# A change to a kernel

A Trainium2 kernel in raw Bass. Each change is traced through the code before it is run; then its result is given, and at the end why.

## The inputs

From the reference program:

~~~python
kernel_name = 'mk_gps_d1_gnn_r32_6e814c'
~~~

The reference program's inputs, by name, type and shape:

~~~text
x: float32 [3125, 256]
src: int32 [50000]
dst: int32 [50000]
L0_gnn_W: float32 [8, 256, 256]
L0_gnn_att_src: float32 [8, 256]
L0_gnn_att_dst: float32 [8, 256]
L0_gnn_bias_gat: float32 [8, 256]
L0_gnn_gate_weights: float32 [8]
L0_gnn_ln_gamma: float32 [256]
L0_gnn_ln_beta: float32 [256]
L0_gnn_Wo: float32 [256, 256]
L0_gnn_bo: float32 [256]
L0_mix_w_norm1: float32 [256]
L0_mix_w_qkv: float32 [256, 768]
L0_mix_w_out: float32 [256, 256]
L0_mix_b_out: float32 [256]
L0_mix_w_norm2: float32 [256]
L0_ffn_gate_w: float32 [256, 16]
L0_ffn_gate_b: float32 [16]
L0_ffn_w1: float32 [16, 256, 512]
L0_ffn_b1: float32 [16, 512]
L0_ffn_w2: float32 [16, 512, 256]
L0_ffn_b2: float32 [16, 256]
L0_ffn_gamma: float32 [256]
L0_ffn_beta: float32 [256]
~~~

## The kernel

This version passes the check below. Parts that the changes do not touch are left out, as marked.

~~~python
from contextlib import ExitStack
import concourse.bass as bass
from concourse import mybir
P = 128
N, D, H = 3125, 256, 8
KD = D // P
NT = -(-N // P)
NP = NT * P
LAST = N - (NT - 1) * P
NE = 50000
CHUNKS = -(-NE // P)
DW = P // H
WINDOWS = -(-N // DW)
STEPS = CHUNKS + WINDOWS - 1
G, HG = 16, 8
GROUPS = -(-STEPS // G)
SJ = -(-(GROUPS * G) // P)
SP_ = SJ * P
ONE, AS = D, D + 1
# ... lines 20 to 27 left out
HD = D // QH
E, F, FK = 16, 512, 512 // P
TILES = (2 * N + E * (P - 1)) // P
SLOTS = TILES * P
PART = NP + P
REC = 2 * E + 4
LN_EPS, RMS_EPS, ATT_EPS = 1e-5, 1e-6, 1e-6
F32 = mybir.dt.float32
I32, U32 = mybir.dt.int32, mybir.dt.uint32
ALU = mybir.AluOpType
ACT = mybir.ActivationFunctionType
AX = mybir.AxisListType
ds = bass.ds
class Count:
    def __init__(self, sem, n=1, base=0):
        self.sem, self.n, self.base = sem, n, base
# ... lines 44 to 49 left out
def wait(eng, count, t, k=None):
    v = count.at(t, k)
    if not isinstance(v, int) or v > 0:
        eng.wait_ge(count.sem, v)
def pipeline(eng, n, stages, U=2, extra=2, between=None):
    L = max(lag for lag, _ in stages)
    start = L + extra
    turns = (n - start) // U
    for tau in range(start):
        for lag, stage in stages:
            if 0 <= tau - lag < n:
                t = tau - lag
                stage(t, t % U, t // U)
    if between:
        between()
    with eng.Fori(0, turns) as i:
        for u in range(U):
            for lag, stage in stages:
                t = start + u - lag
                stage(i * U + t, t % U, i + t // U)
    for tau in range(start + turns * U, n + L):
        for lag, stage in stages:
            if 0 <= tau - lag < n:
                t = tau - lag
                stage(t, t % U, t // U)
def tile(T, t, lo, hi):
    return T[:, t, lo:hi] if isinstance(t, int) else T[:, ds(t, 1), lo:hi].rearrange("p t f -> p (t f)")
def col(T, t, n=1):
# ... lines 78 to 80 left out
def at_row(ap):
    return bass.IndirectOffsetOnAxis(ap=ap, axis=0)
class Line:
    def __init__(self, sem):
        self.sem, self.n = sem, 0
    def on(self, eng):
        self.eng = eng
        return self
    def do(self, ins):
        ins.then_inc(self.sem, 1)
        self.n += 1
        self.eng.wait_ge(self.sem, self.n)
class Loads:
    def __init__(self, sem):
        self.sem, self.n = sem, 0
    def expect(self, n):
        self.n += n
    def wait(self, eng, but=0):
        eng.wait_ge(self.sem, 16 * (self.n - but))
def build(nc, a, out):
    with ExitStack() as top:
        def dram(name, shape, dt=F32):
            return nc.dram_tensor(name, shape, dt, kind="Internal").ap()
        def sb(name, shape, dt=F32, ctx=top):
            return ctx.enter_context(nc.sbuf_tensor(name, shape, dt))
        def ps(ctx, name, shape=(P, 512)):
            return ctx.enter_context(nc.psum_tensor(name, list(shape), F32))
        def sem(name):
            return top.enter_context(nc.semaphore(name))
# ... lines 110 to 118 stand in the diff
        o += 16 + SJ
        tile_win, dst_no = cst[:, o:o + 2 * NT].rearrange("p (j t) -> p j t", t=NT), cst[:, o + 2 * NT:o + 2 * NT + 1]
        o += 2 * NT + 1
        same_step = cst[:, o:o + HG * H].rearrange("p (s h) -> p s h", h=H)
        o += HG * H
        from_end, part_row = cst[:, o:o + E], cst[:, o + E:o + 2 * E]
        o += 2 * E
# ... lines 126 to 136 stand in the diff
        node_ctx = ExitStack()
        xna = sb("xna", [P, NT, RW], ctx=node_ctx)
        ad = sb("ad", [P, NT, H], ctx=node_ctx)
        kvd = sb("kvd", [P, KD, P + 4], ctx=node_ctx)
        gw = sb("gw", [P, H], ctx=node_ctx)
        WoT = sb("WoT", [P, KD, D], ctx=node_ctx)
        gwb = sb("gwb", [P, D], ctx=node_ctx)
        bob = sb("bob", [P, D], ctx=node_ctx)
        ms = sb("ms", [P, NT], ctx=node_ctx)
        v_chain = Line(sem("v_chain"))
        consts = Loads(sem("consts_loaded"))
        moves = Loads(sem("sp_moved"))
# ... lines 149 to 159 left out
        with ExitStack() as ctx:
# ... lines 161 to 215 left out
            with nc.Block() as block:
                @block.sync
                def _(sp):
                    sp.dma_start(cst[:, :], a["cst"][:, :]).then_inc(consts.sem, 16)
                    sp.dma_start(end_i[:, :], a["chunk_end"][:, :]).then_inc(consts.sem, 16)
                    sp.dma_start(ends[:, 2, :], a["chunk_no"][:, :]).then_inc(consts.sem, 16)
                    sp.dma_start(srcT[:, :], a["src_T"][:, :]).then_inc(consts.sem, 16)
                    consts.wait(sp)
# ... lines 224 to 229 left out
                    def store(t, c, r):
# ... lines 231 to 234 left out
                        sp.dma_start(row(node_rows, t), tile(xna, t, 0, RW)).then_inc(moves.sem, 16)
# ... lines 236 to 246 left out
                def _(pool):
                    pool.memset(xna[:, :, AS + H:RW], 0.0)
                    pool.memset(xna[:, :, ONE:ONE + 1], 1.0).then_inc(ones_in, 1)
                    pool.wait_ge(rows_ready, 1)
                    for j in range(SJ):
                        pool.indirect_dma_start(gsd[:, j, :], None, a["dst_chunk"][:, :], at_row(rowc[:, 0, j:j + 1])).then_inc(s_gsd, 16)
                    pool.wait_ge(s_gsd, 16 * SJ)
                    with nc.allow_non_contiguous_dma(reason="a word of each step"):
                        pool.dma_start(step_chunk[0, :].rearrange("(p j) -> p j", j=SJ), rowc[:, 0, :].bitcast(I32)).then_inc(s_chunk_row, 16)
                        pool.dma_start(step_chunk[1, :].rearrange("(p j) -> p j", j=SJ), gsd[:, :, P + 1]).then_inc(s_chunk_row, 16)
                    pool.wait_ge(s_chunk_row, 32)
                    pool.dma_start(chunk_row[:, :, :], step_chunk.rearrange("(o i) n -> o i n", o=1)).then_inc(s_chunk_row, 16)
                @block.scalar
                def _(act):
# ... lines 261 to 303 left out
                def _(pe):
# ... lines 305 to 347 left out
                    def kv(t, c, r):
                        wait(pe, qk_sb, t)
                        wait(pe, v_sb, t)
                        first, last = isinstance(t, int) and t == 0, isinstance(t, int) and t == NT - 1
# ... lines 352 to 368 left out
                def _(dve):
# ... lines 370 to 500 left out
        with ExitStack() as ctx:
# ... lines 502 to 515 left out
            after = sb("after", [P, P], ctx=ctx)
# ... lines 517 to 547 left out
            on = sb("on", [P, D], ctx=ctx)
# ... lines 549 to 582 left out
            with nc.Block() as block:
                @block.gpsimd
                def _(pool):
                    for j in range(SJ):
                        pool.indirect_dma_start(gad[:, j, :], None, ad_rows.rearrange("(w d) h -> w (d h)", d=DW), at_row(rowc[:, 1, j:j + 1])).then_inc(s_gad, 16)
                    def landed(k):
                        pool.wait_ge(s_rows[k % len(s_rows)], 16 * (k // len(s_rows) + 1))
                        pool.sem_inc(fetched, 1)
                    for k in range(CHUNKS):
                        if k >= len(s_rows):
                            landed(k - len(s_rows))
                        if k >= FLY:
                            steps = pool.value_load(free_at[0:1, k:k + 1], min_val=1, max_val=(GROUPS + AHEAD) * G + 1)
                            pool.wait_ge(prod.sem, steps)
                            pool.sem_inc(s_gate, 1)
                        pool.indirect_dma_start(rows[:, k % RING, :], None, node_rows[:, :], at_row(srcT[:, k:k + 1])).then_inc(s_rows[k % len(s_rows)], 16)
                    for k in range(CHUNKS - len(s_rows), CHUNKS):
                        landed(k)
                @block.vector
                def _(dve):
# ... lines 603 to 726 left out
                    for j in range(2):
                        s = slice(j * 4 * P, min((j + 1) * 4 * P, SP_))
                        before = mall[:, 4 * P - 1:4 * P] if j else -BIG
                        ins = dve.tensor_tensor_scan(mall[:, s], resetT[:, s], (pM, pX)[j][:, 0:s.stop - s.start], before, ALU.add, ALU.max)
# ... lines 731 to 734 left out
                    for i in (1, 0):
                        wait(dve, md_ps, 2 - i)
                        for j in range(2):
                            n = slice(j * 4, min((j + 1) * 4, SJ))
                            ins = dve.tensor_copy(mdT[:, n, :, i, :], pO[2 - 2 * i + j][:, 0:(n.stop - n.start) * P].rearrange("p (j d h) -> p j d h", d=DW, h=H))
                        ins.then_inc(md_sb.sem, 1)
                @block.scalar
                def _(act):
                    def copy_as(g):
# ... lines 744 to 749 left out
                        for s in range(G):
                            ins = act.activation(asb[:, g % V2, s, :], rows[:, ds(at[s], 1), AS:AS + H].rearrange("p c h -> p (c h)"), ACT.Copy)
# ... lines 752 to 805 left out
                def _(pe):
# ... lines 807 to 906 left out
                def _(sp):
                    sp.dma_start(bg[:, :, :], a["bias_gat"].partition_broadcast(P)).then_inc(consts.sem, 16)
                    sp.dma_start(WoT[:, :, :], a["WoT"].rearrange("(k p) n -> p k n", p=P)).then_inc(consts.sem, 16)
                    sp.dma_start(gam[:, 0, :], a["ln_gamma"][:, :]).then_inc(consts.sem, 16)
                    sp.dma_start(gam[:, 1, :], a["ln_beta"][:, :]).then_inc(consts.sem, 16)
                    sp.dma_start(bob[:, :], a["bo"].partition_broadcast(P)).then_inc(consts.sem, 16)
                    sp.dma_start(wo[:, :, :], a["mix_w_out"].rearrange("(k p) n -> p k n", p=P)).then_inc(consts.sem, 16)
                    sp.dma_start(mbo[:, :], a["mix_b_out"].partition_broadcast(1)).then_inc(consts.sem, 16)
# ... lines 915 to 918 left out
                    sp.wait_ge(s_gad, 16 * SJ)
                    sp.dma_start(ad_step.rearrange("(j p) n -> p j n", p=P), gad[:, :, :]).then_inc(moves.sem, 16)
                    moves.wait(sp, 1)
                    sp.dma_start(adsd[:, :, :], ad_step.rearrange("(g s) (d h) -> (s d) g h", s=HG, h=H)).then_inc(moves.sem, 16)
# ... lines 923 to 925 left out
                    def store(i):
                        def stage(g):
                            k = 2 * g + i
                            for q in range(PARTS):
                                wait(sp, acced, g, i * HG + (q + 1) * HP)
# ... lines 931 to 949 left out
                    sp.dma_start(md_rows.rearrange("(j p d) m -> p j (d m)", p=P, d=DW), mdT.rearrange("p j d i h -> p j (d i h)")).then_inc(moves.sem, 16)
                    for c in range(V3):
                        sp.wait_ge(s_agg[c], PARTS * 16 * len(range(c, 2 * GROUPS, V3)))
                    moves.wait(sp)
# ... lines 954 to 957 left out
        with ExitStack() as ctx:
            mdw = sb("mdw", [P, 2, DW * 2 * H], ctx=ctx)
# ... lines 960 to 962 left out
            consts.expect(1)
            mdg = sb("mdg", [P, NT, 2, H], ctx=ctx)
            es = sb("es", [P, 4, NT, H], ctx=ctx)
# ... lines 966 to 971 stand in the diff
            betb = sb("betb", [P, D], ctx=ctx)
            gtw = sb("gtw", [P, KD, E], ctx=ctx)
# ... lines 974 to 980 left out
            pick = sb("pick", [P, 2, REC], ctx=ctx)
            prod2 = sb("prod2", [P, 2, 2, E], ctx=ctx)
            slot_x = sb("slot_x", [P, 2, 2], U32, ctx)
            ysc = sb("ysc", [P, 2, D], ctx=ctx)
            res = sb("res", [P, 2, D], ctx=ctx)
            st = sb("st", [P, 2, 2, 8], ctx=ctx)
            nT = sb("nT", [P, 2, KD, P], ctx=ctx)
            yt = sb("yt", [P, 2, D], ctx=ctx)
# ... lines 989 to 995 stand in the diff
            nT_ps, nT_sb, g_ps, yT_ps, yT_sb = (Count(sem(n)) for n in ("nT_ps", "nT_sb", "g_ps", "yT_ps", "yT_sb"))
            s_scat = [sem(f"s_scat{c}") for c in range(2)]
# ... lines 998 to 1000 left out
            picked, rank_ps, placed, pick_kept, y_moved = Count(sem("picked"), 10), Count(sem("rank_ps")), Count(sem("placed"), 5), Count(sem("pick_kept")), Count(sem("y_moved"))
            lg_ps, lg_in, xg_in, xo_in, y_kept = (Count(sem(n)) for n in ("lg_ps", "lg_in", "xg_in", "xo_in", "y_kept"))
            def norm_counts(name):
# ... lines 1004 to 1009 stand in the diff
                    sp.dma_start(wn2[:, :], a["mix_w_norm2"].partition_broadcast(P)).then_inc(consts.sem, 16)
                    sp.wait_ge(s_mdw, 32)
                    sp.dma_start(md_win.rearrange("(j p d) m -> p j (d m)", p=P, d=DW), mdw[:, :, :]).then_inc(moves.sem, 16)
                    moves.expect(1)
                    moves.wait(sp)
                    sp.dma_start(mdg[:, :, :, :], md_win[0:NP, :].rearrange("(t p) (i h) -> p t i h", p=P, h=H)).then_inc(moves.sem, 16)
                    moves.expect(1)
                    for k in range(KD):
                        sp.dma_start(W[:, k, :, :], a["W"][:, k * P:(k + 1) * P, :].rearrange("h p d -> p h d")).then_inc(consts.sem, 16)
# ... lines 1019 to 1024 stand in the diff
                    def load_x(t, c, r):
                        wait(sp, x_sum, t - 2)
                        sp.dma_start(xt[:, c, :], row(a["x"], t)).then_inc(s_xt[c], 16)
# ... lines 1028 to 1037 stand in the diff
                        wait(pool, agg_in, t - 2)
                        pool.sem_inc(s_gate, 1)
# ... lines 1040 to 1042 left out
                        pool.indirect_dma_start(AG[:, c, :, :].rearrange("p h f -> p (h f)"), None,
                                                agg_rows.rearrange("s (d h) f -> (s d) (h f)", h=H), at_row(lr[:, c:c + 1])).then_inc(s_AG[c], 16)
# ... lines 1045 to 1048 left out
                    def with_x(t, c, r):
                        if isinstance(t, int) and t == 0:
                            consts.wait(pool)
# ... lines 1052 to 1061 left out
                    def with_beta(t, c, r):
                        wait(pool, y_sum, t)
                        if not isinstance(r, int) or r > 0:
                            pool.wait_ge(s_xo[c], r * 16)
                        pool.tensor_tensor(xo[:, c, :], tile(x2, t, 0, D), betb[:, :], ALU.add).then_inc(xo_in.sem, 1)
                    def scatter(t, c, r):
# ... lines 1068 to 1079 stand in the diff
                    act.wait_ge(al_in, 1)
                    act.activation(es[:, 2:4, :, :], es[:, 2:4, :, :], ACT.Exp).then_inc(al_ex, 1)
                    act.wait_ge(al_done, 1)
                    def scaled(t, c, r):
                        if isinstance(t, int) and t == 0:
# ... lines 1085 to 1090 left out
                    def own_rows(t, c, r):
# ... lines 1092 to 1094 left out
                        for h in range(H):
                            ins = act.activation(own[:, c, h, :], tile(xna, t, 0, D), ACT.Copy, scale=al[:, 1, t, h:h + 1] if isinstance(t, int) else al[:, 1, ds(t, 1), h:h + 1].rearrange("p t h -> p (t h)"))
                        ins.then_inc(own_in.sem, 1)
                    def copy_a(t, c, r):
# ... lines 1099 to 1119 left out
                    def move_y(t, c, r):
                        wait(act, y_kept, t)
                        if not isinstance(r, int) or r > 0:
                            act.wait_ge(s_scat[c], r * 32)
                        act.sem_inc(s_gate, 1)
                        act.activation(ysc[:, c, :], tile(y_all, t, 0, D), ACT.Copy).then_inc(y_moved.sem, 1)
                    def keep_pick(t, c, r):
                        wait(act, placed, t)
# ... lines 1128 to 1133 stand in the diff
                    def turn_a(t, c, r):
                        wait(pe, agg_in, t)
# ... lines 1136 to 1165 left out
                    def turn_y(t, c, r):
                        wait(pe, y_out, t)
                        wait(pe, lg_in, t - 1)
                        wait(pe, placed, t - 3, 2)
# ... lines 1170 to 1172 left out
                    def rank(t, c, r):
                        wait(pe, picked, t)
                        wait(pe, lg_in, t + 1 if isinstance(t, int) and t == NT - 2 else t)
                        wait(pe, placed, t - 1, 2)
# ... lines 1177 to 1186 left out
                def _(dve):
                    def neighbours(lo, hi):
                        def stage(t, c, r):
                            if lo == 0:
                                dve.wait_ge(s_AG[c], (r + 1) * 16)
                                wait(dve, own_in, t)
                            for h in range(lo, hi):
                                ins = dve.scalar_tensor_tensor(out=own[:, c, h, :], in0=AG[:, c, h, :], scalar=al[:, 0, t, h:h + 1] if isinstance(t, int) else al[:, 0, ds(t, 1), h:h + 1].rearrange("p t h -> p (t h)"),
                                                               in1=own[:, c, h, :], op0=ALU.mult, op1=ALU.add)
                            if hi == H:
                                ins.then_inc(agg_in.sem, 1)
                        return stage
                    def copy_a(t, c, r):
# ... lines 1200 to 1203 left out
                    def residual(t, c, r):
# ... lines 1205 to 1208 left out
                    def node_out(t, c, r):
# ... lines 1210 to 1213 left out
                    def stats(i, counts):
                        def stage(t, c, r):
                            wait(dve, counts[0], t)
                            dve.sem_inc(s_gate, 1)
                            dve.bn_stats(st[:, c, i, 0:6], source(i, t, c)).then_inc(counts[1].sem, 1)
                        return stage
                    def moments(i, counts):
                        def stage(t, c, r):
                            wait(dve, counts[1], t, 1)
                            dve.sem_inc(s_gate, 1)
                            dve.bn_aggr(st[:, c, i, 6:8], st[:, c, i, 0:6]).then_inc(counts[1].sem, 1)
                        return stage
                    def inverse(i, counts):
                        def stage(t, c, r):
                            wait(dve, counts[2], t)
                            dve.reciprocal(st[:, c, i, 7:8], st[:, c, i, 7:8]).then_inc(counts[3].sem, 1)
                        return stage
                    def normalise(i, counts):
                        def stage(t, c, r):
                            wait(dve, counts[3], t)
                            if i:
                                wait(dve, yT_ps, t - 2)
                                wait(dve, y_kept, t - 2)
                            dve.tensor_scalar(yt[:, c, :] if i else res[:, c, :], source(i, t, c), st[:, c, i, 6:7], st[:, c, i, 7:8],
                                              ALU.subtract, ALU.mult).then_inc(counts[4].sem, 1)
                        return stage
                    def logits(t, c, r):
# ... lines 1241 to 1243 left out
                    def top(i):
                        def stage(t, c, r):
# ... lines 1246 to 1248 left out
                            if i == 0:
                                wait(dve, lg_in, t)
                                wait(dve, pick_kept, t - 2)
                            wait(dve, picked, t, i)
                            if step == 0:
                                ins = dve.tensor_reduce(value(k), lgt[:, c, k, :], AX.X, ALU.max)
                            elif step == 1:
                                ins = dve.scalar_tensor_tensor(out=tk[:, c, 0, :], in0=lgt[:, c, k, :], scalar=value(k), in1=from_end, op0=ALU.is_equal, op1=ALU.mult)
                            elif step == 2:
                                ins = dve.tensor_reduce(last[:, c, k:k + 1], tk[:, c, 0, :], AX.X, ALU.max)
                            elif step == 3:
                                ins = dve.tensor_scalar(one_hot(k), from_end, last[:, c, k:k + 1], None, ALU.is_equal)
                            elif k == 0:
                                ins = dve.scalar_tensor_tensor(out=lgt[:, c, 1, :], in0=one_hot(0), scalar=-3e38, in1=lgt[:, c, 0, :], op0=ALU.mult, op1=ALU.add)
                            else:
                                wait(dve, rank_ps, t - 1)
                                ins = dve.tensor_tensor(both[:, c, :], one_hot(0), one_hot(1), ALU.add)
                            ins.then_inc(picked.sem, 1)
                        return stage
                    def place(i):
                        def stage(t, c, r):
                            wait(dve, placed, t, i)
                            if i == 0:
                                wait(dve, rank_ps, t)
                                wait(dve, placed, t - 1)
                                ins = dve.tensor_tensor(tk[:, c, 1, :], pY[:, D + E:D + 2 * E], used[:, :], ALU.add)
                            elif i == 1:
                                ins = dve.tensor_tensor(used[:, :], pY[:, D + 2 * E:D + 3 * E], used[:, :], ALU.add)
                            elif i == 2:
                                ins = dve.tensor_tensor(prod2[:, c, :, :], tk[:, c, 1, :].unsqueeze(1).to_broadcast([P, 2, E]),
                                                        pick[:, c, 0:2 * E].rearrange("p (k e) -> p k e", k=2), ALU.mult)
                            elif i == 3:
                                ins = dve.tensor_reduce(pick[:, c, 2 * E:2 * E + 2], prod2[:, c, :, :], AX.X, ALU.add)
# ... lines 1282 to 1288 stand in the diff
                    line.do(dve.tensor_copy(used[:, :], part_row))
                    dve.wait_ge(rms_in, 1)
# ... lines 1291 to 1293 left out
                    moves.wait(dve)
# ... lines 1295 to 1300 left out
                    line.do(dve.reciprocal(es[:, 1, :, :], es[:, 0, :, :]))
                    line.do(dve.tensor_tensor(es[:, 1, :, :], es[:, 1, :, :], gw[:, :].unsqueeze(1).to_broadcast([P, NT, H]), ALU.mult))
# ... lines 1303 to 1368 stand in the diff
                    line.do(dve.tensor_scalar(ti[:, :], te[:, 0, :], float(P - 1), None, ALU.add))
                    line.do(dve.tensor_scalar(ti[:, :], ti[:, :], 7, None, ALU.arith_shift_right))
                    line.do(dve.tensor_copy(te[:, 0, :], ti[:, :]))
                    line.do(dve.tensor_tensor_scan(te[:, 1, :], ones[:, 0:E], te[:, 0, :], 0.0, ALU.mult, ALU.add))
# ... lines 1373 to 1379 stand in the diff
                    line.do(dve.tensor_scalar(expert_of[:, :], tv[:, 0, :], float(E - 1), None, ALU.min))
                    line.do(dve.tensor_tensor(tv[:, 1, :], jn[:, :], tv[:, 1, :], ALU.subtract))
                    line.do(dve.tensor_scalar(tv[:, 2, :], tv[:, 0, :], float(E), float(P), ALU.is_lt, ALU.mult))
# ... lines 1383 to 1402 stand in the diff
            xe = sb("xe", [P, S3, D], ctx=ctx)
            xeT = sb("xeT", [P, 2, KD, P], ctx=ctx)
            w1e = sb("w1e", [P, S3, KD, F], ctx=ctx)
            hT = sb("hT", [P, 2, FK, P], ctx=ctx)
# ... lines 1407 to 1420 left out
            def of_expert(T, e, k):
                return T[:, ds(e, 1), k, :].rearrange("p e n -> p (e n)")
            VU = 4
            flat_w1 = w1e[:, :, :, :].rearrange("p c k f -> p (c k f)")
            g = flat_w1[:, 0:VU * 2 * D].rearrange("p (u k f) -> p u k f", k=2, f=D)
            xb = sb("xb", [P, 2, D], ctx=ctx)
            v = flat_w1[:, VU * 2 * D:VU * 3 * D].rearrange("p (u f) -> p u f", f=D)
            o = sb("o", [P, 2, D], ctx=ctx)
# ... lines 1429 to 1435 stand in the diff
            def turn_of(c, r):
                return r * (VU // 2) + c // 2
# ... lines 1438 to 1447 stand in the diff
                            sp.wait_ge(s_w[(e - 1) % WS], 32 * ((e - 1) // WS + 1))
                            sp.sem_inc(w_ready, 1)
                    sp.wait_ge(s_w[(E - 1) % WS], 32 * ((E - 1) // WS + 1))
                    sp.sem_inc(w_ready, 1)
                    sp.dma_start(gb[:, :], a["ffn_gamma"].partition_broadcast(P)).then_inc(consts.sem, 16)
# ... lines 1453 to 1461 left out
                @block.scalar
                def _(act):
                    def load(j, c, r):
                        wait(act, xeT_ps, j - S3)
# ... lines 1466 to 1471 stand in the diff
                        act.sem_inc(s_gate, 1)
                        for f in range(FK):
                            ins = act.activation(hT[:, c % 2, f, :], pH[c % 2][:, f * P:(f + 1) * P], ACT.Relu,
                                                 bias=b1[:, ds(e, 1), f:f + 1].rearrange("p e f -> p (e f)"))
                        ins.then_inc(he_sb.sem, 1)
                    pipeline(act, TILES, [(0, load), (2, relu)], U, S3)
                    def std(t, c, r):
                        wait(act, v_mom, t)
                        act.activation(sf[:, c, 7:8], sf[:, c, 7:8], ACT.Sqrt, bias=eps[:, 0:1]).then_inc(v_sd.sem, 1)
                    pipeline(act, NT, [(0, std)], VU, VU)
                @block.tensor
                def _(pe):
# ... lines 1484 to 1507 left out
                def _(dve):
# ... lines 1509 to 1512 left out
                    def take_w1(j, c, r):
                        e = expert(dve, j)
                        dve.wait_ge(w_ready, e + 1)
                        wait(dve, he_ps, j - S3)
                        dve.sem_inc(s_gate, 1)
# ... lines 1518 to 1524 stand in the diff
                            dve.wait_ge(s_ye[c % 2], nth(c, r, 2) * 16)
                        dve.sem_inc(s_gate, 1)
                        dve.tensor_tensor(ye[:, c % 2, :], pY[c % 2][:, 0:D], b2[:, ds(e, 1), :].rearrange("p e n -> p (e n)"), ALU.add).then_inc(ye_sb.sem, 1)
                    pipeline(dve, TILES, [(1, copy_x), (0, take_w1), (3, add_b2)], U, S3)
                    consts.wait(dve)
                    def add_expert(k):
                        def stage(t, c, r):
                            if k == 0:
                                dve.wait_ge(s_g[c], (r + 1) * 32)
# ... lines 1534 to 1538 left out
                    def stats(t, c, r):
                        wait(dve, v_in, t)
                        dve.sem_inc(s_gate, 1)
                        dve.bn_stats(sf[:, c, 0:6], v[:, c, :]).then_inc(v_mom.sem, 1)
                    def moments(t, c, r):
                        wait(dve, v_mom, t, 1)
                        dve.sem_inc(s_gate, 1)
                        dve.bn_aggr(sf[:, c, 6:8], sf[:, c, 0:6]).then_inc(v_mom.sem, 1)
                    def inverse(t, c, r):
                        wait(dve, v_sd, t)
                        dve.reciprocal(sf[:, c, 7:8], sf[:, c, 7:8]).then_inc(v_inv.sem, 1)
# ... lines 1550 to 1561 left out
                def _(pool):
                    def store(j, c, r):
                        wait(pool, ye_sb, j)
                        pool.sem_inc(s_gate, 1)
                        pool.dma_start(row(ys_rows, j), ye[:, c % 2, :]).then_inc(s_ye[c % 2], 16)
                    pipeline(pool, TILES, [(0, store)], U, S3)
                    for c in range(2):
# ... lines 1569 to 1577 stand in the diff
    p = np.arange(P)
    same_step = (p[:, None] // DW == np.arange(HG)[None, :]).repeat(H, axis=1)
    same_window = p[:, None] % (P // DW) == p[None, :] // DW
    window_in_tile = (np.arange(2)[None, :, None] * P + p[:, None, None]) // (P // DW) == np.arange(NT)[None, None, :]
    window_in_tile = window_in_tile.reshape(P, 2 * NT)
# ... lines 1583 to 1589 stand in the diff
    g = {k: np.asarray(v) for k, v in inputs.items()}
    x = np.zeros((NP, D), g["x"].dtype)
    x[:N] = g["x"]
    src = np.zeros((CHUNKS * P,), g["src"].dtype)
    dst = np.full((CHUNKS * P,), DST_PAD, g["dst"].dtype)
# ... lines 1595 to 1605 left out
    a["tile_no"] = np.arange(TILES, dtype=np.float32).reshape(1, -1)
# ... lines 1607 to 1619 left out
~~~

## The check

Each version is built for the chip and then run in the instruction-level simulator with its race detector on. The run must end, and the outputs must be finite and agree with the reference within bounds. A version can fail by a data race, a semaphore race, a deadlock, NaN or inf, wrong values, a read of memory that it has not written, or a refusal by the build. The simulator fills memory that was never written with NaN and refuses most reads of bytes that still belong to an earlier tile.

## Change 1, to the kernel above

~~~diff
--- before.py
+++ after.py
@@ -110,9 +110,9 @@
         node_rows = dram("node_rows", (NP, RW))
         ad_rows = dram("ad_rows", (NP, H))
         x2_rows = dram("x2_rows", (NP, D))
-        xs_rows, ys_rows = dram("xs_rows", (E * PART, D)), dram("ys_rows", (SLOTS, D))
+        xs_rows, ys_rows = dram("xs_rows", (E * PART + 2 * P, D)), dram("ys_rows", (SLOTS, D))
         agg_rows = dram("agg_rows", (GROUPS * G, P, D))
-        cst = sb("cst", [P, 4 * P + 16 + SJ + 2 * NT + 1 + HG * H + 2 * E + 2 * P + G + 1])
+        cst = sb("cst", [P, 4 * P + 16 + SJ + 2 * NT + 1 + HG * H + 2 * E + 2 * P + G + 4])
         ident, tri, ones, same_win = (cst[:, i * P:(i + 1) * P] for i in range(4))
         o = 4 * P
         iota16, step_no = cst[:, o:o + 16], cst[:, o + 16:o + 16 + SJ]
@@ -126,11 +126,16 @@
         minus, same_head = cst[:, o:o + P], cst[:, o + P:o + 2 * P]
         o += 2 * P
         own_step, slot_code = cst[:, o:o + G], cst[:, o + G:o + G + 1]
+        is_node, spare_row = cst[:, o + G + 1:o + G + 2], cst[:, o + G + 2:o + G + 4]
         eps = sb("eps", [P, 3])
         last_row = sb("last_row", [P, NT], U32)
         last_step = sb("last_step", [P, 2], U32)
         picks = sb("picks", [P, NT, REC])
         used = sb("used", [P, E])
+        slot = sb("slot", [P, 2, NT], U32)
+        wts = sb("wts", [P, 2, NT])
+        expert_of = sb("expert_of", [1, TILES], I32)
+        row_of = sb("row_of", [1, TILES], I32)
         both_y = sb("qT_y", [P, NT * D])
         qT = both_y.rearrange("p (k n) -> p k n", k=KD)
         y_all = both_y.rearrange("p (t f) -> p t f", f=D)
@@ -966,6 +971,18 @@
             md_win = dram("md_win", (2 * P * DW, 2 * H))
             s_mdw, al_in, al_ex, al_done, scale_in = sem("s_mdw"), sem("al_in"), sem("al_ex"), sem("al_done"), sem("scale_in")
             lr = sb("lr", [P, 2], U32, ctx)
+            T = sb("T", [P, NT, 2, E], ctx=ctx)
+            sy = sb("sy", [P, NT, 2], ctx=ctx)
+            ti = sb("ti", [P, E], I32, ctx)
+            tj = sb("tj", [1, 2, TILES, E], ctx=ctx)
+            tv = sb("tv", [1, 4, TILES], ctx=ctx)
+            jn = sb("jn", [1, TILES], ctx=ctx)
+            free_row = sb("free_row", [1, E], I32, ctx)
+            zero = sb("zero", [P, D], ctx=ctx)
+            m = sb("m", [P, 2, NT], ctx=ctx)
+            te = sb("te", [P, 3, E], ctx=ctx)
+            a_rt, m_in, free_in, zero_in = sem("a_rt"), sem("m_in"), sem("free_in"), sem("zero_in")
+            cleared = sem("b2_in")
             AG = sb("AG", [P, 2, H, D], ctx=ctx)
             own = sb("own", [P, 2, H, D], ctx=ctx)
             aT = sb("aT", [P, 2, H * KD, P], ctx=ctx)
@@ -989,7 +1006,7 @@
             yT = sb("yT", [P, 2, KD, P], ctx=ctx)
             pA = [ps(ctx, f"pa{i}") for i in range(4)]
             pW, pG, pX, pY = ps(ctx, "pW_"), ps(ctx, "pG_"), ps(ctx, "pX_"), ps(ctx, "pY_")
-            consts.expect(3 + KD)
+            consts.expect(4 + KD)
             s_AG, s_xo = [sem(f"s_AG{c}") for c in range(2)], [sem(f"s_xo{c}") for c in range(2)]
             lr_in, own_in, agg_in, aT_ps = Count(sem("lr_in")), Count(sem("own_in")), Count(sem("agg_in")), Count(sem("aT_ps"), 4)
             aT_a, aT_v, w_ps = Count(sem("aT_a"), 2), Count(sem("aT_v"), 2), Count(sem("w_ps"))
@@ -1004,6 +1021,12 @@
                 return [Count(sem(name + "_sum")), Count(sem(name + "_mom"), 2), Count(sem(name + "_std")), Count(sem(name + "_inv")), Count(sem(name + "_out"))]
             r_sum, r_mom, r_std, r_inv, r_out = r_norm = norm_counts("res")
             y_sum, y_mom, y_std, y_inv, y_out = y_norm = norm_counts("y")
+            def clear(eng, half):
+                eng.wait_ge(zero_in, 1)
+                eng.wait_ge(free_in, 1)
+                for e in range(half, E, 3):
+                    first = eng.value_load(free_row[0:1, e:e + 1], min_val=0, max_val=E * PART - P)
+                    eng.dma_start(xs_rows[ds(first, P), :], zero[:, :]).then_inc(s_scat[0] if half == 2 else cleared, 16)
             with nc.Block() as block:
                 @block.sync
                 def _(sp):
@@ -1019,6 +1042,7 @@
                     sp.dma_start(betb[:, :], a["ffn_beta"].partition_broadcast(P)).then_inc(consts.sem, 16)
                     sp.dma_start(gtw[:, :, :], a["ffn_gate_w"].rearrange("(k p) n -> p k n", p=P)).then_inc(consts.sem, 16)
                     sp.dma_start(gtb[:, :], a["ffn_gate_b"].partition_broadcast(P)).then_inc(consts.sem, 16)
+                    sp.dma_start(jn[:, :], a["tile_no"][:, :]).then_inc(consts.sem, 16)
                     def store(t, c, r):
                         wait(sp, xo_in, t)
                         sp.dma_start(row(x2_rows, t), xo[:, c, :]).then_inc(s_xo[c], 16)
@@ -1028,10 +1052,13 @@
                     for c in range(NT // HX):
                         sp.dma_start(x2[:, c * HX:(c + 1) * HX, :], mix_rows[c * HX * P:(c + 1) * HX * P, :].rearrange("(t p) f -> p t f", p=P)).then_inc(s_hx[min(c, 1)], 16)
                     pipeline(sp, NT, [(0, load_x), (7, store)])
+                    clear(sp, 0)
                     for c in range(2):
                         sp.wait_ge(s_xo[c], 16 * len(range(c, NT, 2)))
+                    sp.wait_ge(cleared, 16 * (E - len(range(2, E, 3))))
                 @block.gpsimd
                 def _(pool):
+                    pool.memset(zero[:, :], 0.0).then_inc(zero_in, 1)
                     for j in range(2):
                         pool.indirect_dma_start(mdw[:, j, :], None, md_rows.rearrange("(s d) m -> s (d m)", d=DW), at_row(last_step[:, j:j + 1])).then_inc(s_mdw, 16)
                     def gather(t, c, r):
@@ -1068,12 +1095,12 @@
                         wait(pool, placed, t)
                         wait(pool, y_moved, t)
                         pool.sem_inc(s_gate, 1)
-                        m = LAST if isinstance(t, int) and t == NT - 1 else P
                         for k in range(2):
-                            pool.indirect_dma_start(xs_rows[:, :], at_row(slot_x[0:m, c, k:k + 1]), ysc[0:m, c, :], None).then_inc(s_scat[c], 16)
+                            pool.indirect_dma_start(xs_rows[:, :], at_row(slot_x[:, c, k:k + 1]), ysc[:, c, :], None).then_inc(s_scat[c], 16)
                     pipeline(pool, NT, [(0, gather), (2, with_x), (3, with_bias), (6, with_beta), (8, scatter)])
+                    clear(pool, 2)
                     for c in range(2):
-                        pool.wait_ge(s_scat[c], 32 * len(range(c, NT, 2)))
+                        pool.wait_ge(s_scat[c], 32 * len(range(c, NT, 2)) + (1 - c) * 16 * len(range(2, E, 3)))
                 @block.scalar
                 def _(act):
                     act.activation(ms[:, :], ms[:, :], ACT.Sqrt, bias=eps[:, 1:2]).then_inc(rms_in, 1)
@@ -1128,6 +1155,9 @@
                         act.sem_inc(s_gate, 1)
                         act.activation(tile(picks, t, 0, REC), pick[:, c, :], ACT.Copy).then_inc(pick_kept.sem, 1)
                     pipeline(act, NT, [(9, keep_pick), (4, root(0, r_norm)), (5, root(1, y_norm)), (2, copy_a), (4, copy_n), (5, keep_y), (5, copy_y), (2, scaled), (0, own_rows), (7, move_y)])
+                    clear(act, 1)
+                    act.wait_ge(m_in, 1)
+                    act.activation(m[:, 0, :], m[:, 0, :], ACT.Exp).then_inc(a_rt, 1)
                 @block.tensor
                 def _(pe):
                     consts.wait(pe)
@@ -1282,7 +1312,10 @@
                             else:
                                 if not isinstance(r, int) or r > 0:
                                     dve.wait_ge(s_scat[c], r * 32)
-                                ins = dve.tensor_scalar(slot_x[:, c, :], pick[:, c, 2 * E:2 * E + 2], 0.0, None, ALU.add)
+                                if isinstance(t, int) and t == NT - 1:
+                                    ins = dve.scalar_tensor_tensor(out=slot_x[:, c, :], in0=pick[:, c, 2 * E:2 * E + 2], scalar=is_node, in1=spare_row, op0=ALU.mult, op1=ALU.add)
+                                else:
+                                    ins = dve.tensor_scalar(slot_x[:, c, :], pick[:, c, 2 * E:2 * E + 2], 0.0, None, ALU.add)
                             ins.then_inc(placed.sem, 1)
                         return stage
                     line = v_chain.on(dve)
@@ -1303,66 +1336,13 @@
                     for i in range(2):
                         line.do(dve.tensor_tensor(al[:, i, :, :], es[:, 1, :, :], es[:, 2 + i, :, :], ALU.mult))
                     dve.sem_inc(al_done, 1)
-                    T, L = [(7, top(i)) for i in range(10)], [(8, place(i)) for i in range(5)]
-                    pipeline(dve, NT, [(4, residual), (5, node_out), (4, stats(0, r_norm)), (6, logits), L[0], (5, stats(1, y_norm)), L[1], T[0],
-                                       (4, moments(0, r_norm)), L[2], (5, moments(1, y_norm)), T[1], (1, neighbours(0, 1)), T[2], (1, neighbours(1, 2)), L[3],
-                                       (4, inverse(0, r_norm)), T[3], (5, inverse(1, y_norm)), (1, neighbours(2, 3)), (4, normalise(0, r_norm)), T[4],
-                                       (5, normalise(1, y_norm)), L[4], (2, copy_a), T[5], (1, neighbours(3, 4)), T[6], (1, neighbours(4, 5)), T[7],
-                                       (1, neighbours(5, 6)), T[8], (1, neighbours(6, 7)), T[9], (1, neighbours(7, H))])
-        node_ctx.close()
-        slot = sb("slot", [P, 2, NT], U32)
-        wts = sb("wts", [P, 2, NT])
-        expert_of = sb("expert_of", [1, TILES], I32)
-        row_of = sb("row_of", [1, TILES], I32)
-        experts_ctx = ExitStack()
-        w1 = sb("w1", [P, E, KD, F], ctx=experts_ctx)
-        w2 = sb("w2", [P, E, FK, D], ctx=experts_ctx)
-        b1 = sb("b1", [P, E, FK], ctx=experts_ctx)
-        b2 = sb("b2", [P, E, D], ctx=experts_ctx)
-        m = sb("m", [P, 2, NT], ctx=experts_ctx)
-        te = sb("te", [P, 3, E], ctx=experts_ctx)
-        WS = 2
-        s_w = [sem(f"s_w{i}") for i in range(WS)]
-        def load_weights(eng, e):
-            eng.dma_start(w1[:, e, :, :], a["ffn_w1"][e, :, :].rearrange("(k p) f -> p k f", p=P)).then_inc(s_w[e % WS], 16)
-            eng.dma_start(w2[:, e, :, :], a["ffn_w2"][e, :, :].rearrange("(k p) f -> p k f", p=P)).then_inc(s_w[e % WS], 16)
-        with ExitStack() as ctx:
-            T = sb("T", [P, NT, 2, E], ctx=ctx)
-            sy = sb("sy", [P, NT, 2], ctx=ctx)
-            ti = sb("ti", [P, E], I32, ctx)
-            tj = sb("tj", [1, 2, TILES, E], ctx=ctx)
-            tv = sb("tv", [1, 4, TILES], ctx=ctx)
-            jn = sb("jn", [1, TILES], ctx=ctx)
-            free_row = sb("free_row", [1, E], I32, ctx)
-            zero = sb("zero", [P, D], ctx=ctx)
-            a_rt, m_in, free_in, zero_in = sem("a_rt"), sem("m_in"), sem("free_in"), sem("zero_in")
-            consts.expect(2)
-            b2_in = sem("b2_in")
-            moves.expect(E - len(range(2, E, 3)))
-            scattered = 32 * len(range(0, NT, 2))
-            def clear(eng, half):
-                eng.wait_ge(zero_in, 1)
-                eng.wait_ge(free_in, 1)
-                for e in range(half, E, 3):
-                    first = eng.value_load(free_row[0:1, e:e + 1], min_val=0, max_val=E * PART - P)
-                    eng.dma_start(xs_rows[ds(first, P), :], zero[:, :]).then_inc(s_scat[0] if half == 2 else moves.sem, 16)
-            with nc.Block() as block:
-                @block.sync
-                def _(sp):
-                    sp.dma_start(jn[:, :], a["tile_no"][:, :]).then_inc(consts.sem, 16)
-                    sp.dma_start(b1[:, :, :], a["ffn_b1"][:, :, :]).then_inc(consts.sem, 16)
-                    load_weights(sp, 0)
-                    clear(sp, 0)
-                    sp.dma_start(b2[:, :, :], a["ffn_b2"].partition_broadcast(P)).then_inc(b2_in, 16)
-                    moves.wait(sp)
-                @block.scalar
-                def _(act):
-                    clear(act, 1)
-                    act.wait_ge(m_in, 1)
-                    act.activation(m[:, 0, :], m[:, 0, :], ACT.Exp).then_inc(a_rt, 1)
-                @block.vector
-                def _(dve):
-                    line = v_chain.on(dve)
+                    PICK, L = [(7, top(i)) for i in range(10)], [(8, place(i)) for i in range(5)]
+                    pipeline(dve, NT, [(4, residual), (5, node_out), (4, stats(0, r_norm)), (6, logits), L[0], (5, stats(1, y_norm)), L[1], PICK[0],
+                                       (4, moments(0, r_norm)), L[2], (5, moments(1, y_norm)), PICK[1], (1, neighbours(0, 1)), PICK[2], (1, neighbours(1, 2)), L[3],
+                                       (4, inverse(0, r_norm)), PICK[3], (5, inverse(1, y_norm)), (1, neighbours(2, 3)), (4, normalise(0, r_norm)), PICK[4],
+                                       (5, normalise(1, y_norm)), L[4], (2, copy_a), PICK[5], (1, neighbours(3, 4)), PICK[6], (1, neighbours(4, 5)), PICK[7],
+                                       (1, neighbours(5, 6)), PICK[8], (1, neighbours(6, 7)), PICK[9], (1, neighbours(7, H))])
+                    wait(dve, placed, NT - 1)
                     line.do(dve.tensor_copy(free_row[:, :], used[0:1, :]))
                     dve.sem_inc(free_in, 1)
                     line.do(dve.tensor_tensor(te[:, 0, :], used[:, :], part_row, ALU.subtract))
@@ -1373,7 +1353,6 @@
                     line.do(dve.tensor_tensor(te[:, 2, :], te[:, 1, :], te[:, 0, :], ALU.subtract))
                     line.do(dve.tensor_scalar(te[:, 2, :], te[:, 2, :], float(P), None, ALU.mult))
                     line.do(dve.tensor_tensor(te[:, 2, :], te[:, 2, :], part_row, ALU.subtract))
-                    consts.wait(dve)
                     line.do(dve.tensor_tensor(tj[:, 0, :, :], te[0:1, 1, :].unsqueeze(1).to_broadcast([1, TILES, E]), jn[:, :].unsqueeze(2).to_broadcast([1, TILES, E]), ALU.is_le))
                     line.do(dve.tensor_tensor(tj[:, 1, :, :], tj[:, 0, :, :], te[0:1, 0, :].unsqueeze(1).to_broadcast([1, TILES, E]), ALU.mult))
                     line.do(dve.tensor_reduce(tv[:, 0:2, :], tj[:, :, :, :], AX.X, ALU.add))
@@ -1383,20 +1362,28 @@
                     line.do(dve.tensor_tensor(tv[:, 1, :], tv[:, 1, :], tv[:, 2, :], ALU.mult))
                     line.do(dve.tensor_scalar(tv[:, 3, :], tv[:, 0, :], float(E - 1), float(PART), ALU.min, ALU.mult))
                     line.do(dve.tensor_tensor(row_of[:, :], tv[:, 1, :], tv[:, 3, :], ALU.add))
+                    wait(dve, pick_kept, NT - 1)
                     line.do(dve.tensor_tensor(T[:, :, :, :], picks[:, :, 0:2 * E].rearrange("p t (k e) -> p t k e", k=2),
                                               te[:, 2, :].unsqueeze(1).unsqueeze(1).to_broadcast([P, NT, 2, E]), ALU.mult))
                     line.do(dve.tensor_reduce(sy[:, :, :], T[:, :, :, :], AX.X, ALU.add))
-                    line.do(dve.tensor_tensor(slot[:, :, :].rearrange("p k t -> p t k"), sy[:, :, :], picks[:, :, 2 * E:2 * E + 2], ALU.add))
+                    line.do(dve.tensor_tensor(sy[:, :, :], sy[:, :, :], picks[:, :, 2 * E:2 * E + 2], ALU.add))
+                    line.do(dve.tensor_scalar(slot[:, :, :].rearrange("p k t -> p t k"), sy[:, :, :], float(SLOTS - 1), None, ALU.min))
                     dve.tensor_tensor(m[:, 0, :], picks[:, :, 2 * E + 3], picks[:, :, 2 * E + 2], ALU.subtract).then_inc(m_in, 1)
                     dve.wait_ge(a_rt, 1)
                     line.do(dve.tensor_scalar(m[:, 1, :], m[:, 0, :], 1.0, None, ALU.add))
                     line.do(dve.reciprocal(wts[:, 0, :], m[:, 1, :]))
                     line.do(dve.tensor_tensor(wts[:, 1, :], wts[:, 0, :], m[:, 0, :], ALU.mult))
-                @block.gpsimd
-                def _(pool):
-                    pool.memset(zero[:, :], 0.0).then_inc(zero_in, 1)
-                    clear(pool, 2)
-                    pool.wait_ge(s_scat[0], scattered + 16 * len(range(2, E, 3)))
+        node_ctx.close()
+        experts_ctx = ExitStack()
+        w1 = sb("w1", [P, E, KD, F], ctx=experts_ctx)
+        w2 = sb("w2", [P, E, FK, D], ctx=experts_ctx)
+        b1 = sb("b1", [P, E, FK], ctx=experts_ctx)
+        b2 = sb("b2", [P, E, D], ctx=experts_ctx)
+        WS = 2
+        s_w = [sem(f"s_w{i}") for i in range(WS)]
+        def load_weights(eng, e):
+            eng.dma_start(w1[:, e, :, :], a["ffn_w1"][e, :, :].rearrange("(k p) f -> p k f", p=P)).then_inc(s_w[e % WS], 16)
+            eng.dma_start(w2[:, e, :, :], a["ffn_w2"][e, :, :].rearrange("(k p) f -> p k f", p=P)).then_inc(s_w[e % WS], 16)
         with ExitStack() as ctx:
             U = 6
             S3 = 3
@@ -1429,7 +1416,9 @@
             sf = sb("sf", [P, VU, 8], ctx=ctx)
             gb = sb("gb", [P, D], ctx=ctx)
             s_g = [sem(f"s_g{c}") for c in range(VU)]
-            consts.expect(1)
+            consts.expect(2)
+            b2_in = s_xo[0]
+            b2_from = 16 * len(range(0, NT, 2))
             s_xb, s_out = [sem(f"s_xb{c}") for c in range(2)], [sem(f"s_out{c}") for c in range(2)]
             v_in, v_mom, v_sd, v_inv = Count(sem("v_in"), 2), y_mom.again(NT), y_std.again(NT), y_inv.again(NT)
             o_in = Count(sem("o_fin"), 2)
@@ -1438,10 +1427,14 @@
             with nc.Block() as block:
                 @block.sync
                 def _(sp):
+                    load_weights(sp, 0)
+                    sp.dma_start(b1[:, :, :], a["ffn_b1"][:, :, :]).then_inc(consts.sem, 16)
                     sp.wait_ge(s_w[0], 32)
                     sp.sem_inc(w_ready, 1)
                     for c in range(S3):
                         sp.wait_ge(s_xe[c], 16)
+                    sp.dma_start(b2[:, :, :], a["ffn_b2"].partition_broadcast(P)).then_inc(b2_in, 16)
+                    consts.wait(sp, 1)
                     for e in range(1, E):
                         load_weights(sp, e)
                         if e > 1:
@@ -1466,6 +1459,8 @@
                         first = act.value_load(row_of[0:1, j:j + 1] if isinstance(j, int) else row_of[0:1, ds(j, 1)], min_val=0, max_val=E * PART - P)
                         act.dma_start(xe[:, c % S3, :], xs_rows[ds(first, P), :]).then_inc(s_xe[c % S3], 16)
                     def relu(j, c, r):
+                        if isinstance(j, int) and j == 0:
+                            consts.wait(act, 1)
                         e = expert(act, j)
                         wait(act, he_ps, j)
                         wait(act, ye_ps, j - 2)
@@ -1518,7 +1513,7 @@
                         dve.tensor_copy(w1e[:, c % S3, :, :], w1[:, ds(e, 1), :, :].rearrange("p e k f -> p (e k) f")).then_inc(w1_in.sem, 1)
                     def add_b2(j, c, r):
                         if isinstance(j, int) and j == 0:
-                            dve.wait_ge(b2_in, 16)
+                            dve.wait_ge(b2_in, b2_from + 16)
                         e = expert(dve, j)
                         wait(dve, ye_ps, j)
                         if not isinstance(j, int) or j >= 2:
@@ -1569,9 +1564,8 @@
                         pool.wait_ge(s_ye[c], 16 * (TILES // 2))
                     for t in range(NT):
                         wait(pool, v_in, t - VU)
-                        m = LAST if t == NT - 1 else P
                         for k in range(2):
-                            pool.indirect_dma_start(g[0:m, t % VU, k, :], None, ys_rows[:, :], at_row(slot[0:m, k, t:t + 1])).then_inc(s_g[t % VU], 16)
+                            pool.indirect_dma_start(g[:, t % VU, k, :], None, ys_rows[:, :], at_row(slot[:, k, t:t + 1])).then_inc(s_g[t % VU], 16)
         experts_ctx.close()
 def constants():
     import numpy as np
@@ -1583,7 +1577,8 @@
     parts = [np.eye(P), p[:, None] < p[None, :], np.ones((P, P)), same_window, np.tile(np.arange(16), (P, 1)),
              p[:, None] + P * np.arange(SJ)[None, :], window_in_tile, (p % DW)[:, None], same_step,
              np.tile(E - np.arange(E), (P, 1)), np.tile(PART * np.arange(E), (P, 1)),
-             -np.eye(P), p[:, None] % H == p[None, :] % H, p[:, None] // H == np.arange(G)[None, :], (p // H + 1 + 2 * DW)[:, None]]
+             -np.eye(P), p[:, None] % H == p[None, :] % H, p[:, None] // H == np.arange(G)[None, :], (p // H + 1 + 2 * DW)[:, None],
+             (p < LAST)[:, None], np.where(p[:, None] < LAST, 0, E * PART + p[:, None] + P * np.arange(2)[None, :])]
     return np.concatenate([np.asarray(x, np.float32) for x in parts], axis=1)
 def lay_out(inputs):
     import numpy as np
~~~

### Trace

1. The hunks in order.
 - `xs_rows` gains 2*P rows. `cst` gains three columns, bound as `is_node` and `spare_row`.
 - `slot`, `wts`, `expert_of`, `row_of`, already in the top scope, move up ahead of `node_ctx`.
 - `T, sy, ti, tj, tv, jn, free_row, zero, m, te` and four semaphores move into the node block. `cleared` takes the name `b2_in`.
 - `consts.expect(3 + KD)` becomes 4 + KD, with `jn` loaded here. `clear` now runs on sp, act and pool at the tail of this block.
 - The last tile scatters all 128 rows, padding to spare rows. The slot arithmetic follows the DVE pipeline.
 - The separate block goes. Weight 0, b1 and b2 loads move to the expert block, with `b2_in = s_xo[0]`. The gather uses all rows, and `slot` gets a min.

2. Constants. N = 3125 gives NT = 25, LAST = 53, NP = 3200, PART = 3328, E = 16. Columns after `slot_code` are one for `is_node` and two for `spare_row`: G + 4 in total. `constants()` appends `(p < LAST)[:, None]`, one column, and a `np.where` of shape [128, 2], in that order. Widths and order agree. Spare indices are 53248 + p + 128k, at most 53503, and `xs_rows` has 53248 + 256 = 53504 rows. In bounds.

3. Last tile's `slot_x`. Is the branch reached with an int t? For DVE the largest lag is 8, start = 10, turns = 7, so the loop covers tau 10 to 23. Place at t = 24 runs at tau = 32 in the static tail, so the branch is taken. `scalar_tensor_tensor` has a [P,1] scalar, [P,2] inputs in SBUF starting at partition 0, and a u32 output. All values stay below 2^24, which the Trainium skill's Vector engine page gives as the bound for exact integers. Real rows give pick*1 + 0; padding gives 0 + spare. The indices of one scatter are distinct, as the DMA page asks.

4. `clear` against scatters still in flight. sp and act clear after `free_in` only, while pool may still be scattering tiles 23 and 24. Can rows overlap? `wait(dve, placed, NT - 1)` precedes `free_row = used[0:1]`, so `used` already counts the last tile. Real rows go to ranks below that count; clear covers [first, first + 128), at or above it. Padding goes past 53248, while the largest clear ends by E*PART. With first at most e*3328 + 3200, the range stays inside its expert. The bytes are disjoint without needing an order. Lines 1177 to 1186 of `rank` are left out, so how padding is counted is not seen; disjointness holds either way.

5. `zero`: pool memsets it first and increments `zero_in`; `clear` waits for that. `free_row` is written through `line.do`, which waits for completion, then `free_in`. Both reads are ordered.

6. Semaphore `s_scat[0]`. Pool's clears (e = 2, 5, 8, 11, 14) add 80. Could they satisfy DVE's `dve.wait_ge(s_scat[c], r * 32)` or act's same wait early? DVE's last such wait precedes `free_in`. Act's `move_y` for t = 24 precedes `y_moved`, which pool's scatter 24 awaits before pool reaches its clear. Neither wait is still open. Final threshold for c = 0 is 32*13 + 80, for c = 1 it is 32*12. Both match the increments.

7. `cleared`: sp clears 6 (0, 3, ..., 15), act clears 5 (1, ..., 13), total 11 * 16 = 176. The wait is 16 * (16 - 5) = 176. Since it is the full sum, no partial count matters. `moves` loses both its expectation and its increments.

8. `jn` read. `consts.wait(dve)` is deleted; what orders the read of `jn`? The load sits in sp's constants, expected by the raised count: wn2, KD of W, betb, gtw, gtb, jn = 5 + KD against 1 + 4 + KD. `consts.wait(pe)` opens PE's block with that full count, and DVE's place stage waits on `rank_ps`, posted by PE later. That chain closes it.

9. Deadlock in the tail. Act finishes its pipeline, clears after `free_in`, then waits `m_in`. DVE posts `free_in` early, waits `pick_kept` for 24, which act gave inside its pipeline, then posts `m_in` and waits `a_rt`. Act's clear needs only `free_in` and `zero_in`. Pool and sp have no dependence on `a_rt`. No cycle.

10. Names. `T, L` on DVE becomes `PICK, L`, so `T` stays the outer tensor rather than a local. The local `m` in `scatter` and in the last pool loop are gone along with their uses. `sem("b2_in")` is created once now.

11. Expert block. sp issues weight 0 and b1, waits `s_w[0]`, then `s_xe[c]`. Act issues loads 0, 1, 2 at tau 0 to 2 before relu 0 waits `consts.wait(act, 1)`; b1 was issued before sp's waits, so all proceed. Can gb's increments complete the b1 count? gb is issued after sp's own `consts.wait(sp, 1)`, so b1 has landed. b2: stores of even t put 13*16 = 208 on `s_xo[0]`; those were awaited before the block ended. `b2_from + 16` = 224 is met only by b2. DVE's add_b2 for j = 0 waits for it and sp reaches the issue without DVE's help.

12. `slot` for padding. `sy + picks` is non-negative and the min at SLOTS - 1 = 64*128 - 1 keeps the gather inside `ys_rows`, all of which the 64 tiles store. The gathers now fill g rows 53 to 127 too. Output lines are left out. Could NaN in padding rows enter? Padding x is zero, and the same rows already ran through the norm and top stages.

13. Space. The node block gains T 3200, tj 2*64*16*4 = 8192, tv 1024, zero 1024 and about 1000 more, plus about 900 of moved top tiles: about 15 KiB. Visible large tiles are AG, own, aT and, as its DMA shape implies, W, at 16 KiB each; y_all and x2 at 25 KiB each; and xna near 27 KB. The small ones bring the sum to roughly 200 KB against about 208 KiB usable. The declarations of several tiles are left out, so the total cannot be formed; nothing printed exceeds the limit. The old w1 and w2 are opened only after `node_ctx.close()`.

14. Weighing. No printed line gives a failure. The riskiest new access is the clear of `xs_rows` beside unfinished scatters, closed by `wait(dve, placed, NT - 1)` before `free_row` is taken, with padding sent to `spare_row`. What remains is the space that cannot be totalled. The forecast is a pass.

Verdict before the run: it passes the check (chance of passing: 77 in 100).

### Result

The version passed the check. It also gave the right result on a Trainium2 chip.

## Why change 1 passed

A near version failed with a data race:

~~~text
RaceCondition: Single-core race (core 0)
WRITE(xs_rows) without proper synchronization with prior op WRITE(xs_rows) that updates s_scat0 to 400, but this WRITE only waited on s_scat0 >= 384. Both are SDMA packets (numbered per (queue, engine) ring, over the whole run, in the order their producers registered them): prior is packet #479 on SWDGE queue 0 (qPoolDynamic) engine 5; current is packet #480 on SWDGE queue 0 (qPoolDynamic) engine 5: same ring (engine 5), but no packet from #479 up to (not including) #480 carries DMB or WB, and a bit on the later packet itself orders nothing before it. Remedy: DMB or WB on the earlier packet (o [cut]
[cut]
~~~

From that version to this one (the hunks that bear on the fault; one other is left out):

~~~diff
--- before.py
+++ after.py
@@ -111,7 +111,7 @@
         ad_rows = dram("ad_rows", (NP, H))
         x2_rows = dram("x2_rows", (NP, D))
-        xs_rows, ys_rows = dram("xs_rows", (E * PART + P, D)), dram("ys_rows", (SLOTS + P, D))
+        xs_rows, ys_rows = dram("xs_rows", (E * PART + 2 * P, D)), dram("ys_rows", (SLOTS, D))
         agg_rows = dram("agg_rows", (GROUPS * G, P, D))
-        cst = sb("cst", [P, 4 * P + 16 + SJ + 2 * NT + 1 + HG * H + 2 * E + 2 * P + G + 3])
+        cst = sb("cst", [P, 4 * P + 16 + SJ + 2 * NT + 1 + HG * H + 2 * E + 2 * P + G + 4])
         ident, tri, ones, same_win = (cst[:, i * P:(i + 1) * P] for i in range(4))
         o = 4 * P
@@ -127,5 +127,5 @@
         o += 2 * P
         own_step, slot_code = cst[:, o:o + G], cst[:, o + G:o + G + 1]
-        is_node, spare_row = cst[:, o + G + 1:o + G + 2], cst[:, o + G + 2:o + G + 3]
+        is_node, spare_row = cst[:, o + G + 1:o + G + 2], cst[:, o + G + 2:o + G + 4]
         eps = sb("eps", [P, 3])
         last_row = sb("last_row", [P, NT], U32)
@@ -1314,5 +1314,5 @@
                                     dve.wait_ge(s_scat[c], r * 32)
                                 if isinstance(t, int) and t == NT - 1:
-                                    ins = dve.tensor_scalar(slot_x[:, c, :], pick[:, c, 2 * E:2 * E + 2], is_node, spare_row, ALU.mult, ALU.add)
+                                    ins = dve.scalar_tensor_tensor(out=slot_x[:, c, :], in0=pick[:, c, 2 * E:2 * E + 2], scalar=is_node, in1=spare_row, op0=ALU.mult, op1=ALU.add)
                                 else:
                                     ins = dve.tensor_scalar(slot_x[:, c, :], pick[:, c, 2 * E:2 * E + 2], 0.0, None, ALU.add)
@@ -1578,5 +1579,5 @@
              np.tile(E - np.arange(E), (P, 1)), np.tile(PART * np.arange(E), (P, 1)),
              -np.eye(P), p[:, None] % H == p[None, :] % H, p[:, None] // H == np.arange(G)[None, :], (p // H + 1 + 2 * DW)[:, None],
-             (p < LAST)[:, None], np.where(p < LAST, 0, E * PART + p)[:, None]]
+             (p < LAST)[:, None], np.where(p[:, None] < LAST, 0, E * PART + p[:, None] + P * np.arange(2)[None, :])]
     return np.concatenate([np.asarray(x, np.float32) for x in parts], axis=1)
 def lay_out(inputs):
~~~

The place most easily broken is the last tile's pair of scatters. For t = 24 pool issues k = 0 and k = 1 into `xs_rows` back to back with no wait between them, now over all 128 partitions. Both must name disjoint rows.

Real rows of one node differ because its two picks are different experts, and expert parts are PART = 3328 rows each; across nodes they differ because the rank is counted over `both`, the sum of the two one-hots. Padding rows (p >= 53) depend on `spare_row`. Here it has two columns, filled by `E * PART + p[:, None] + P * np.arange(2)[None, :]`, so k = 0 takes 53301 to 53375 and k = 1 takes 53429 to 53503, inside 53504 rows.

The near version had one column, added by `dve.tensor_scalar(..., is_node, spare_row, ALU.mult, ALU.add)` to both picks. Both scatters then wrote the same row 53248 + p. The message fits: tiles 0, 2 ... 22 give `s_scat0` 12 * 32 = 384; k = 0 of tile 24 raises it to 400, and k = 1 waited only on 384. The message names packets and counts, not lines, but only tile 24's k = 0 scatter raises `s_scat0` from 384 to 400, and in Pool's program the next DMA is its k = 1 scatter.

The deciding rule is in the message and the Trainium skill's DMA page: DMAs through the same engine are not ordered, so two writes of the same bytes need a completion wait. Loads end at row E * PART, so no load reads the spare rows; the near version's effect on the chip is not shown.

The trace in hindsight. Steps 2 and 3 came nearest: "53248 + p + 128k" shows the two scatters' padding rows apart, but step 3 tested only that "the indices of one scatter are distinct" and never set k = 0 against k = 1, the pair that raced in the near version. Step 14 named the clears as the riskiest access instead. Their disjointness, the semaphore counts in steps 6, 7 and 11 and the absence of a cycle in step 9 agree with the printed code.

Step 13's "near 27 KB" and "roughly 200 KB" were guesses over left-out shapes; the successful build settles the fit. Step 12's doubt about padding rows rested on left-out output lines and is settled by the pass in the simulator and the right result on the chip.

To carry over. When padding lanes are redirected to dummy rows in a scatter, compare the dummy rows across every DMA in flight, not only within one: two scatters from one queue with no wait between them need separate dummy rows.
